# A change to a kernel

A Trainium2 kernel in Tile. Each change is traced through the code before it is run; then its result is given, and at the end why.

## The inputs

From the reference program:

~~~python
kernel_name = 'mk_decoder_preln_d4_seqx_r8_cc23e3'
~~~

The reference program's inputs, by name, type and shape:

~~~text
x: float32 [16, 100, 128]
ctx_768: float32 [16, 1444, 96]
mask_BxS_bf1: bool [16, 100]
mask_BxS2_bf1: bool [16, 1444]
L0_attn_ln_g: float32 [128]
L0_attn_ln_b: float32 [128]
L0_attn_w_qkv: float32 [384, 128]
L0_attn_b_qkv: float32 [384]
L0_attn_w_ent: float32 [1, 128]
L0_attn_b_ent: float32 [1]
L0_attn_w_out: float32 [128, 128]
L0_attn_b_out: float32 [128]
L0_xattn_Wq: float32 [128, 1024]
L0_xattn_Wk: float32 [96, 1024]
L0_xattn_Wv: float32 [96, 1024]
L0_xattn_Wo: float32 [1024, 128]
L0_xattn_bo: float32 [128]
L0_ffn_gate_w: float32 [128, 8]
L0_ffn_gate_b: float32 [8]
L0_ffn_w1: float32 [8, 128, 512]
L0_ffn_w3: float32 [8, 128, 512]
L0_ffn_w2: float32 [8, 512, 128]
L1_attn_w_attn: float32 [384, 128]
L1_attn_w_proj: float32 [128, 128]
L1_xattn_Wq: float32 [128, 128]
L1_xattn_bq: float32 [128]
L1_xattn_Wk: float32 [128, 96]
L1_xattn_bk: float32 [128]
L1_xattn_Wv: float32 [128, 96]
L1_xattn_bv: float32 [128]
L1_ffn_gate_w: float32 [16, 128]
L1_ffn_expert_bias: float32 [16]
L1_ffn_w1: float32 [16, 64, 128]
L1_ffn_b1: float32 [16, 64]
L1_ffn_w2: float32 [16, 128, 64]
L1_ffn_b2: float32 [16, 128]
L1_ffn_w3: float32 [16, 64, 128]
L1_ffn_b3: float32 [16, 64]
L1_ffn_sw1: float32 [128, 128]
L1_ffn_sb1: float32 [128]
L1_ffn_sw2: float32 [128, 128]
L1_ffn_sb2: float32 [128]
L1_ffn_sw3: float32 [128, 128]
L1_ffn_sb3: float32 [128]
L2_attn_q1_w: float32 [128, 128]
L2_attn_q2_w: float32 [128, 128]
L2_attn_k1_w: float32 [128, 128]
L2_attn_k2_w: float32 [128, 128]
L2_attn_v_w: float32 [256, 128]
L2_attn_c_w: float32 [128, 256]
L2_attn_subln_w: float32 [16]
L2_attn_lq1: float32 [8]
L2_attn_lk1: float32 [8]
L2_attn_lq2: float32 [8]
L2_attn_lk2: float32 [8]
L2_attn_bn_gamma: float32 [128]
L2_attn_bn_beta: float32 [128]
L2_xattn_wq: float32 [128, 128]
L2_xattn_bq: float32 [128]
L2_xattn_wk: float32 [96, 128]
L2_xattn_bk: float32 [128]
L2_xattn_wv: float32 [96, 128]
L2_xattn_bv: float32 [128]
L2_xattn_wo: float32 [128, 128]
L2_xattn_bo: float32 [128]
L2_ffn_router_w: float32 [8, 128]
L2_ffn_router_b: float32 [8]
L2_ffn_w1: float32 [8, 128, 512]
L2_ffn_b1: float32 [8, 512]
L2_ffn_w2: float32 [8, 512, 128]
L2_ffn_b2: float32 [8, 128]
L2_ffn_gamma: float32 [128]
L2_ffn_beta: float32 [128]
L3_attn_Wq: float32 [128, 128]
L3_attn_bq: float32 [128]
L3_attn_Wk: float32 [128, 128]
L3_attn_bk: float32 [128]
L3_attn_Wv: float32 [128, 128]
L3_attn_bv: float32 [128]
L3_attn_Wo: float32 [128, 128]
L3_attn_bo: float32 [128]
L3_xattn_Wq: float32 [128, 128]
L3_xattn_Wk: float32 [96, 128]
L3_xattn_Wv: float32 [96, 128]
L3_xattn_W_film_in: float32 [128, 256]
L3_xattn_b_film_in: float32 [256]
L3_xattn_W_film_out: float32 [128, 256]
L3_xattn_b_film_out: float32 [256]
L3_xattn_g_norm_in: float32 [128]
L3_xattn_b_norm_in: float32 [128]
L3_xattn_g_norm_out: float32 [128]
L3_xattn_b_norm_out: float32 [128]
L3_xattn_g_ffn: float32 [128]
L3_xattn_b_ffn: float32 [128]
L3_xattn_W1: float32 [128, 512]
L3_xattn_b1: float32 [512]
L3_xattn_W2: float32 [512, 128]
L3_xattn_b2: float32 [128]
L3_xattn_log_dt: float32 [128]
L3_xattn_A_re: float32 [128, 64]
L3_xattn_A_im: float32 [128, 64]
L3_xattn_C_re: float32 [128, 64]
L3_xattn_C_im: float32 [128, 64]
L3_xattn_D_skip: float32 [128]
L3_xattn_mod_gate: float32 []
L3_ffn_wg: float32 [8, 128]
L3_ffn_bg: float32 [8]
L3_ffn_Wgate: float32 [8, 512, 128]
L3_ffn_Wup: float32 [8, 512, 128]
L3_ffn_Wdown: float32 [8, 128, 512]
~~~

## The kernel

This version passes the check below. Parts that the changes do not touch are left out, as marked.

~~~python
import math
from contextlib import ExitStack
import numpy as np
import concourse.bass as bass
import concourse.tile as tile
from concourse import bass_utils, mybir
F32 = mybir.dt.float32
U8 = mybir.dt.uint8
AF = mybir.ActivationFunctionType
ALU = mybir.AluOpType
AX = mybir.AxisListType
PSUM = bass.MemoryType.PSUM
B, S, D = 16, 100, 128
NT = B * S
G4 = 4 * S
NG = B // 4
CK = 1444
CD = 96
CA = CD + 1
NCH = 12
CKP = NCH * 128
NH = 16
BIG = 1e30
MARK = -3e38
LAMBDA_INIT = 0.8 - 0.6 * math.exp(-0.3)
def _pack(parts, axis):
    at, n = {}, 0
    for name, a in parts:
        at[name] = (n, a.shape[axis])
        n += a.shape[axis]
    return np.ascontiguousarray(np.concatenate([a for _, a in parts], axis=axis)), at
def _layout(i):
    f = np.float32
    arr = {}
    row = lambda name: i[name].reshape(1, -1)
    col = lambda v: np.ascontiguousarray(v.reshape(-1, 128).T)
    ctx = i["ctx_768"]
    arr["ctxT"] = np.concatenate([ctx.transpose(0, 2, 1), np.ones((B, 1, CK), f)], axis=1)
    cn = np.zeros((B, CKP, CA), f)
    cn[:, :CK, :CD] = ctx
    cn[:, :CK, CD] = 1.0
# ... lines 42 to 47 stand in the diff
        ("l0_bo", row("L0_attn_b_out")), ("l0x_bo", row("L0_xattn_bo")), ("l0_bg", row("L0_ffn_gate_b")),
        ("l1_eb", row("L1_ffn_expert_bias")), ("l1_sb2", row("L1_ffn_sb2")),
        ("l2_sub", row("L2_attn_subln_w")),
        ("l2_lq1", row("L2_attn_lq1")), ("l2_lk1", row("L2_attn_lk1")),
        ("l2_lq2", row("L2_attn_lq2")), ("l2_lk2", row("L2_attn_lk2")),
        ("l2x_bo", row("L2_xattn_bo")), ("l2_b2", i["L2_ffn_b2"][0:1]),
        ("l2_gamma", row("L2_ffn_gamma")), ("l2_beta", row("L2_ffn_beta")),
        ("l3_bq", row("L3_attn_bq")), ("l3_bk", row("L3_attn_bk")), ("l3_bv", row("L3_attn_bv")),
        ("l3_bo", row("L3_attn_bo")), ("l3x_b2", row("L3_xattn_b2")),
        ("l3x_go", row("L3_xattn_g_norm_out")), ("l3x_bo", row("L3_xattn_b_norm_out")),
        ("l3_bg", row("L3_ffn_bg")), ("mg", i["L3_xattn_mod_gate"].reshape(1, 1)),
    ]
    arr["rowv"], rat = _pack(rows, 1)
    cols = [
        ("l0_g", col(i["L0_attn_ln_g"])), ("l0_b", col(i["L0_attn_ln_b"])),
        ("l0_bqk", col(i["L0_attn_b_qkv"][:256])),
        ("l1_b1", np.concatenate([col(i["L1_ffn_b1"]), col(i["L1_ffn_sb1"])], axis=1)),
        ("l1_b3", np.concatenate([col(i["L1_ffn_b3"]), col(i["L1_ffn_sb3"])], axis=1)),
        ("l2_bng", col(i["L2_attn_bn_gamma"])), ("l2_bnb", col(i["L2_attn_bn_beta"])),
        ("l2_b1", col(i["L2_ffn_b1"][0])),
        ("fi", col(i["L3_xattn_b_film_in"])), ("fo", col(i["L3_xattn_b_film_out"])),
        ("g_in", col(i["L3_xattn_g_norm_in"])), ("b_in", col(i["L3_xattn_b_norm_in"])),
        ("g_ffn", col(i["L3_xattn_g_ffn"])), ("b_ffn", col(i["L3_xattn_b_ffn"])),
        ("l3x_b1", col(i["L3_xattn_b1"])),
        ("log_dt", col(i["L3_xattn_log_dt"])), ("D", col(i["L3_xattn_D_skip"])),
        ("A_re", i["L3_xattn_A_re"]), ("A_im", i["L3_xattn_A_im"]),
        ("C_re", i["L3_xattn_C_re"]), ("C_im", i["L3_xattn_C_im"]),
    ]
    arr["colv"], cat = _pack(cols, 1)
    p, q = np.arange(128)[:, None], np.arange(128)[None, :]
    tri = np.where(p >= q, 0.0, -BIG)[:, :S]
    tri3 = np.where(p >= q, 5.0, -10000.0)[:, :S]
# ... lines 80 to 86 stand in the diff
    arr["cst"], kat = _pack([(n, np.asarray(a, f)) for n, a in consts], 1)
    wts = [
        ("l0_qkv", np.concatenate([i["L0_attn_w_qkv"], i["L0_attn_w_ent"]]).T), ("l0_out", i["L0_attn_w_out"].T),
        ("l0_gw", i["L0_ffn_gate_w"]),
        ("l1_qkv", i["L1_attn_w_attn"].T), ("l1_out", i["L1_attn_w_proj"].T), ("l1_gw", i["L1_ffn_gate_w"].T),
        ("l2_qk", np.concatenate([i["L2_attn_" + n] for n in ("q1_w", "q2_w", "k1_w", "k2_w")]).T),
        ("l2_v", i["L2_attn_v_w"].T),
        ("l2_c", i["L2_attn_c_w"].T.reshape(2, 128, 128).transpose(1, 0, 2).reshape(128, 256)),
        ("l2_w1", i["L2_ffn_w1"][0]),
        ("l2_w2", i["L2_ffn_w2"][0].reshape(4, 128, 128).transpose(1, 0, 2).reshape(128, 512)),
        ("l3_qkv", np.concatenate([i["L3_attn_Wq"], i["L3_attn_Wk"], i["L3_attn_Wv"]]).T),
        ("l3_out", i["L3_attn_Wo"].T),
        ("l3x_fi", i["L3_xattn_W_film_in"]), ("l3x_fo", i["L3_xattn_W_film_out"]),
        ("l3x_w1", i["L3_xattn_W1"]),
        ("l3x_w2", i["L3_xattn_W2"].reshape(4, 128, 128).transpose(1, 0, 2).reshape(128, 512)),
        ("l3_gw", i["L3_ffn_wg"].T),
    ]
    arr["wts"], wat = _pack(wts, 1)
    def heads(w, nh):
        d = w.shape[0] // nh
        return w.reshape(nh, d, w.shape[1]).transpose(1, 0, 2)
    def cross(tag, wqT, wk, wv, nh, bq, wo):
        d = wqT.shape[0] // nh
        parts = [("q", heads(wqT, nh).reshape(d, -1)), ("k", heads(wk.T, nh).reshape(d, -1))]
        if bq is not None:
            parts.append(("bq", np.ascontiguousarray(bq.reshape(nh, d).T)))
        if wo is not None:
            parts += [("v", heads(wv.T, nh).reshape(d, -1)), ("o", heads(wo, nh).reshape(d, -1))]
        arr[tag], at = _pack(parts, 1)
        return at
    z = lambda n: np.zeros((1, n), f)
    up = lambda w, b: np.concatenate([w, b.reshape(1, -1)])
# ... lines 119 to 123 left out
    arr["l1x_v"] = up(i["L1_xattn_Wv"].T, i["L1_xattn_bv"])
    qa, qb = np.zeros((128, 2, 4, 32), f), np.zeros((128, 2, 1), f)
    ka, va = np.zeros((CA, 2, 4, 32), f), np.zeros((CA, 2, 4, 32), f)
    hm, so = np.zeros((4, 32, 4), f), np.zeros((4, 32, 4, NH, 9), f)
    uk, uv = up(i["L2_xattn_wk"], i["L2_xattn_bk"]), up(i["L2_xattn_wv"], i["L2_xattn_bv"])
    for r in range(4):
        for a in range(4):
# ... lines 131 to 137 left out
            so[r, o + np.arange(9), a, h, np.arange(9)] = 1.0
    arr["l2x"], xat["l2x"] = _pack([
        ("q", qa.reshape(128, 256)), ("bq", qb.reshape(128, 2)), ("hm", hm.reshape(128, 4)),
        ("so", so.reshape(128, 576)), ("wo", i["L2_xattn_wo"])], 1)
    arr["l2xk"], xat["l2xk"] = _pack([("k", ka.reshape(CA, 256)), ("v", va.reshape(CA, 256))], 1)
    xat["l3x"] = cross("l3x", i["L3_xattn_Wq"].T, up(i["L3_xattn_Wk"], z(128)), None, 4, None, None)
    arr["l3x_v"] = i["L3_xattn_Wv"]
    def moe(wa, wb, wc):
        t = [w.transpose(1, 0, 2).reshape(128, -1) for w in (wa, wb)]
        t.append(wc.reshape(8, 4, 128, 128).transpose(2, 0, 1, 3).reshape(128, -1))
        return np.concatenate(t, axis=1)
    arr["l0f"] = moe(i["L0_ffn_w1"], i["L0_ffn_w3"], i["L0_ffn_w2"])
    arr["l3f"] = moe(i["L3_ffn_Wgate"].transpose(0, 2, 1), i["L3_ffn_Wup"].transpose(0, 2, 1),
                     i["L3_ffn_Wdown"].transpose(0, 2, 1))
    l1 = [np.concatenate([i["L1_ffn_" + a].reshape(1024, 128), i["L1_ffn_s" + a]]).T for a in ("w1", "w3")]
    w2 = np.concatenate([i["L1_ffn_w2"].transpose(0, 2, 1).reshape(1024, 128), i["L1_ffn_sw2"].T])
    l1.append(w2.reshape(9, 128, 128).transpose(1, 0, 2).reshape(128, -1))
    arr["l1f"] = np.concatenate(l1, axis=1)
    arr["l1_b2"] = i["L1_ffn_b2"]
    return {k: np.ascontiguousarray(v) for k, v in arr.items()}, rat, cat, kat, wat, xat
class Decoder:
    def __init__(self, tc, ctx, ins, at, out):
        self.tc, self.nc, self.ins, self.out = tc, tc.nc, ins, out
        self.rat, self.cat, self.kat, self.wat, self.xat = at
        nc = self.nc
        cp = self.cp = ctx.enter_context(tc.tile_pool(name="const", bufs=1))
        self.fw = ctx.enter_context(tc.tile_pool(name="fw", bufs=1))
        self.X = cp.tile([S, B, D], F32, name="X")
        nc.sync.dma_start(out=self.X, in_=ins["x"])
        def load(name, rows=128, eng=None):
            n = ins[name].shape[-1]
            t = cp.tile([rows, n], F32, name=f"{name}_sb")
            (eng or nc.sync).dma_start(out=t, in_=ins[name])
# ... lines 171 to 173 left out
        nr = ins["rowv"].shape[-1]
        self.rowv = cp.tile([S, nr], F32, name="rowv_sb")
        nc.scalar.dma_start(out=self.rowv, in_=ins["rowv"].to_broadcast([S, nr]))
        self.wts = load("wts")
        self.l1_b2 = load("l1_b2", 16)
        self.l1x_v = load("l1x_v", CA)
        self.l3x_v = load("l3x_v", CD)
        tm = cp.tile([S, B], U8, name="tm8")
        nc.scalar.dma_start(out=tm, in_=ins["tmask"])
        self.tm = cp.tile([S, B], F32, name="tm")
        nc.vector.tensor_copy(self.tm, tm)
        self.ident = self.k("ident")
# ... lines 186 to 193 left out
    def k(self, n):
        a, w = self.kat[n]
        return self.cst[:, a : a + w]
# ... lines 197 to 202 left out
    def w(self, n, lo=0, width=None):
        a, w = self.wat[n]
        return self.wts[:, a + lo : a + (w if width is None else lo + width)]
    def copy(self, out, in_):
        self.flip ^= 1
        if self.flip:
            self.nc.vector.tensor_copy(out, in_)
        else:
            self.nc.scalar.copy(out, in_)
    def ln(self, pool, src, dst, eps):
        nc = self.nc
        st = pool.tile([S, B, 6], F32, tag="ln_st", name="ln_st")
# ... lines 215 to 219 left out
        nc.scalar.activation(sd, mv[:, :, 1], AF.Sqrt, bias=self.eps[eps][:S])
        rs = pool.tile([S, B], F32, tag="ln_rs", name="ln_rs")
        nc.vector.reciprocal(rs, sd)
        for b in range(B):
            eng = nc.gpsimd if b % 2 else nc.vector
            eng.tensor_scalar(dst[:, b, :], src[:, b, :], mv[:, b, 0:1], rs[:, b : b + 1], ALU.subtract, ALU.mult)
    def turn(self, psp, src, dst, scale=None, bias=None):
        nc = self.nc
        for g in range(NG):
            ps = psp.tile([128, 512], F32, tag="ps", name="ps_turn")
            for j in range(4):
                nc.tensor.transpose(ps[:, j * S : (j + 1) * S], src[:, 4 * g + j, :], self.ident[:S, :S])
            o = dst[:, g * G4 : (g + 1) * G4]
            if scale is None:
                self.copy(o, ps[:, :G4])
            else:
                nc.vector.tensor_scalar(o, ps[:, :G4], scale, bias, ALU.mult, ALU.add)
    def add_rows(self, dst, row):
        self.nc.gpsimd.tensor_tensor(dst, dst, row.unsqueeze(1).to_broadcast([S, B, D]), ALU.add)
    def attn_scores(self, b, wp, psS, qT, kT, mask, mode):
# ... lines 240 to 269 left out
        nc.scalar.activation(
            sc.rearrange("p h k -> p (h k)"), sc.rearrange("p h k -> p (h k)"), AF.Exp,
            scale=(1.0 / 1.5 if mode == "clip" else 1.0),
        )
        return sc
    def attn_pv(self, wp, psT, psO, sc, va, dv):
        nc = self.nc
        pt = wp.tile([S, NH, S], F32, tag="pt", name="pt")
        for g in range(4):
            ps = psT.tile([128, 512], F32, tag="ps", name="ps_pt")
# ... lines 280 to 286 left out
        rs = wp.tile([S, NH], F32, tag="rs", name="rs")
# ... lines 288 to 292 left out
        ps = psT.tile([128, 512], F32, tag="ps", name="ps_ot")
# ... lines 294 to 305 left out
            ps = psp.tile([128, 512], F32, tag="ps", name="ps_proj")
# ... lines 307 to 314 left out
    def attn_pools(self, st):
        tc = self.tc
        wp = st.enter_context(tc.tile_pool(name="wp", bufs=2))
        w1 = st.enter_context(tc.tile_pool(name="w1", bufs=1))
        psS = st.enter_context(tc.tile_pool(name="psS", bufs=2, space=PSUM))
        psT = st.enter_context(tc.tile_pool(name="psT", bufs=2, space=PSUM))
        psO = st.enter_context(tc.tile_pool(name="psO", bufs=2, space=PSUM))
        return wp, w1, psS, psT, psO
    def l0_attn(self):
        nc = self.nc
        with ExitStack() as st:
            wp, w1, psS, psT, psO = self.attn_pools(st)
# ... lines 327 to 355 left out
    def attn_loop(self, wp, psS, psT, psO, qT, kT, mask, mode, va, wo, scale):
        nc = self.nc
        nxt = self.attn_scores(0, wp, psS, qT, kT, mask, mode)
        for b in range(B):
# ... lines 360 to 362 left out
            pv, rs = self.attn_pv(wp, psT, psO, sc, va[:, b], 8)
# ... lines 364 to 369 left out
        nc.vector.tensor_reduce(s, src, AX.X, ALU.add, apply_absolute_value=True)
        ones = w1.tile([128, 128], F32, tag="ones", name="ones")
        nc.vector.memset(ones, 1.0)
        ps = psO.tile([128, 512], F32, tag="po", name="ps_q")
# ... lines 374 to 385 left out
    def l1_attn(self):
        nc = self.nc
        with ExitStack() as st:
            wp, w1, psS, psT, psO = self.attn_pools(st)
# ... lines 390 to 399 left out
            for b in range(B):
# ... lines 401 to 403 left out
                self.copy(va[:, b, :, 0:8], ps[:S, :128].rearrange("p (h e) -> p h e", h=NH))
            self.attn_loop(wp, psS, psT, psO, qT, kT, self.k("tri")[:S], "add", va, wo, 1.0)
    def l2_attn(self):
        nc = self.nc
        with ExitStack() as st:
            wp, w1, psS, psT, psO = self.attn_pools(st)
            self.ln(w1, self.X, self.XN, 1e-5)
            self.turn(psT, self.XN, self.XT)
            XT = self.XT
            bst = w1.tile([128, NG, 6], F32, name="bst")
            for g in range(NG):
# ... lines 415 to 418 left out
            nc.scalar.activation(bsd, bmv[:, 1:2], AF.Sqrt, bias=self.eps[1e-5])
# ... lines 420 to 422 left out
            for g in range(NG):
                v = XT[:, g * G4 : (g + 1) * G4]
                nc.vector.tensor_scalar(v, v, bmv[:, 0:1], brs, ALU.subtract, ALU.mult)
                nc.gpsimd.tensor_scalar(v, v, self.c("l2_bnb"), None, ALU.add)
            t = []
            for j in range(4):
                d = w1.tile([128, NT], F32, name=f"qk{j}")
                self.project(psT, self.w("l2_qk", 128 * j, 128), XT, d, None, 1.0 / math.sqrt(8.0) if j < 2 else 1.0)
                t.append(d)
            va = w1.tile([S, B, NH, 17], F32, name="va")
            nc.gpsimd.memset(va[:, :, :, 16:17], 1.0)
            for b in range(B):
# ... lines 435 to 437 left out
                self.copy(va[:, b, :, 0:16], ps[:S, :256].rearrange("p (h e) -> p h e", h=NH))
            e = []
            for j in (1, 2):
                pr = w1.tile([S, 8], F32, name=f"lp{j}")
                nc.vector.tensor_tensor(pr, self.r(f"l2_lq{j}"), self.r(f"l2_lk{j}"), ALU.mult)
                sm = w1.tile([S, 1], F32, name=f"ls{j}")
                nc.vector.tensor_reduce(sm, pr, AX.X, ALU.add)
                nc.scalar.activation(sm, sm, AF.Exp)
                e.append(sm)
            nlam = w1.tile([S, 1], F32, name="nlam")
            nc.vector.tensor_tensor(nlam, e[1], e[0], ALU.subtract)
# ... lines 449 to 451 left out
            def scores(u):
                b, j = divmod(u, 2)
                return self.attn_scores(b, wp, psS, t[j], t[2 + j], None, "none")
            nxt = scores(0)
            for u in range(2 * B):
                b, j = divmod(u, 2)
                sc = nxt
                if u + 1 < 2 * B:
                    nxt = scores(u + 1)
                pv, rs = self.attn_pv(wp, psT, psO, sc, va[:, b], 16)
                if j == 0:
                    y1 = wp.tile([S, NH, 16], F32, tag="y1", name="y1")
                    nc.vector.tensor_tensor(y1, pv[:, :, 0:16], rs.unsqueeze(2).to_broadcast([S, NH, 16]), ALU.mult)
                    continue
                y = Y[:, b]
                nc.vector.tensor_scalar(rs, rs, nlam, None, ALU.mult)
                y2 = wp.tile([S, NH, 16], F32, tag="y2", name="y2")
                nc.vector.tensor_tensor(y2, pv[:, :, 0:16], rs.unsqueeze(2).to_broadcast([S, NH, 16]), ALU.mult)
# ... lines 470 to 473 left out
            nc.scalar.activation(ss, ss, AF.Sqrt, bias=self.eps[1e-5][:S], scale=1.0 / 16.0)
# ... lines 475 to 478 left out
            for b in range(B):
# ... lines 480 to 482 left out
                self.attn_out(b, wp, psT, psO, o.rearrange("p h e -> p (h e)"), self.w("l2_c"), 1.0)
    def l3_attn(self):
        nc = self.nc
        with ExitStack() as st:
            wp, w1, psS, psT, psO = self.attn_pools(st)
            self.ln(w1, self.X, self.XN, 1e-5)
            self.turn(psT, self.XN, self.XT)
# ... lines 490 to 492 left out
            qk = [w1.tile([S, B, NH, 8], F32, name=f"tm{j}") for j in range(2)]
# ... lines 494 to 497 left out
            for b in range(B):
# ... lines 499 to 501 left out
                for j, bias in enumerate(("l3_bq", "l3_bk", "l3_bv")):
                    d = va[:, b, :, 0:8] if j == 2 else qk[j][:, b]
                    nc.vector.tensor_tensor(d, v3(ps[:S, 128 * j : 128 * j + 128]), v3(self.r(bias)), ALU.add)
                for j in range(2):
                    sq = wp.tile([S, NH, 8], F32, tag="sq", name="sq")
                    nc.gpsimd.tensor_tensor(sq, qk[j][:, b], qk[j][:, b], ALU.mult)
                    nc.vector.tensor_reduce(ss[j][:, b, :], sq, AX.X, ALU.add)
            qkT = []
            for j in range(2):
# ... lines 511 to 516 left out
                for b in range(B):
                    nc.gpsimd.tensor_tensor(
                        qk[j][:, b], qk[j][:, b], rn[:, b, :].unsqueeze(2).to_broadcast([S, NH, 8]), ALU.mult
                    )
                d = w1.tile([128, NT], F32, name=f"qkT{j}")
                self.turn(psT, qk[j].rearrange("p b h e -> p b (h e)"), d)
                qkT.append(d)
            self.attn_loop(wp, psS, psT, psO, qkT[0], qkT[1], self.k("tri3")[:S], "clip", va, self.w("l3_out"), 0.5)
    def xattn_weights(self, tag, nh, d, scale, xw, psA):
        nc, at = self.nc, self.xat[tag]
        raw = self.fw.tile([128, 12288], F32, tag="big", name=f"{tag}_raw")
        n = self.ins[tag].shape[-1]
        nc.sync.dma_start(out=raw[:d, :n], in_=self.ins[tag])
        v = {}
        for key, (a, w) in at.items():
            v[key] = raw[:d, a : a + w].rearrange("p (h e) -> p h e", h=nh)
        wqk = xw.tile([128, nh, CA], F32, name=f"{tag}_wqk")
        for h0 in range(0, nh, 5):
            m = min(5, nh - h0)
            ps = psA.tile([128, 512], F32, tag="ps", name="ps_w")
            for j in range(m):
                nc.tensor.matmul(ps[:, j * CA : (j + 1) * CA], lhsT=v["q"][:, h0 + j, :], rhs=v["k"][:, h0 + j, :],
                                 start=True, stop=True)
            nc.scalar.mul(wqk[:, h0 : h0 + m, :].rearrange("p h e -> p (h e)"), ps[:, : m * CA], scale)
        cq = xw.tile([CA, nh], F32, name=f"{tag}_cq")
        if "bq" in v:
            ps = psA.tile([128, 512], F32, tag="ps", name="ps_w")
            for h in range(nh):
                nc.tensor.matmul(ps[:CA, h : h + 1], lhsT=v["k"][:, h, :], rhs=v["bq"][:, h, :], start=True, stop=True)
            nc.vector.tensor_scalar(cq, ps[:CA, :nh], scale, None, ALU.mult)
        else:
            nc.vector.memset(cq, 0.0)
        if "o" not in v:
            return wqk, cq, None
        wvo = xw.tile([CA, nh, D], F32, name=f"{tag}_wvo")
        for h0 in range(0, nh, 4):
            m = min(4, nh - h0)
            ps = psA.tile([128, 512], F32, tag="ps", name="ps_w")
            for j in range(m):
                nc.tensor.matmul(ps[:CA, j * D : (j + 1) * D], lhsT=v["v"][:, h0 + j, :], rhs=v["o"][:, h0 + j, :],
                                 start=True, stop=True)
            self.copy(wvo[:, h0 : h0 + m, :].rearrange("p h e -> p (h e)"), ps[:CA, : m * D])
        return wqk, cq, wvo
    def queries(self, b, nh, wqk, cq, wp, psA):
        nc = self.nc
        qk = wp.tile([CA, nh, S], F32, tag="qk", name="qk")
        for h0 in range(0, nh, 4):
            m = min(4, nh - h0)
            ps = psA.tile([128, 512], F32, tag="ps", name="ps_qk")
            for j in range(m):
                nc.tensor.matmul(ps[:CA, j * S : (j + 1) * S], lhsT=wqk[:, h0 + j, :],
                                 rhs=self.XT[:, b * S : (b + 1) * S], start=True, stop=True)
            nc.vector.tensor_tensor(
                qk[:, h0 : h0 + m, :], ps[:CA, : m * S].rearrange("p (h q) -> p h q", h=m),
                cq[:, h0 : h0 + m].unsqueeze(2).to_broadcast([CA, m, S]), ALU.add,
            )
        return qk
    def xattn(self, tag, nh, d, scale, bo, taps=False):
        nc, tc, ins = self.nc, self.tc, self.ins
        with ExitStack() as st:
            xw = st.enter_context(tc.tile_pool(name="xw", bufs=1))
            wp = st.enter_context(tc.tile_pool(name="wp", bufs=2))
            cx = st.enter_context(tc.tile_pool(name="cx", bufs=2))
            psS = st.enter_context(tc.tile_pool(name="psS", bufs=2, space=PSUM))
            psA = st.enter_context(tc.tile_pool(name="psA", bufs=2, space=PSUM))
            s4 = self.s4d_pools(st) if taps else None
            wqk, cq, wvo = self.xattn_weights(tag, nh, d, scale, xw, psA)
            if wvo is None:
                wvo = self.l1x_v.unsqueeze(1)
            P = []
            for j in range(2):
                t = xw.tile([128, CKP], F32, name=f"P{j}")
                nc.gpsimd.memset(t[:, CK:], 0.0)
                P.append(t)
            self.ln(xw, self.X, self.XN, 1e-5)
            self.turn(psA, self.XN, self.XT)
            if bo is not None:
                self.add_rows(self.X, bo)
            R = nh * S
            units = [(b, r0, min(128, R - r0)) for b in range(B) for r0 in range(0, R, 128)]
            N = len(units)
            ctx, qks, sts, pts, tts = {}, {}, {}, {}, {}
            def fetch(b):
                ct = cx.tile([CA, CK], F32, tag="ct", name="ct")
                nc.sync.dma_start(out=ct[:CD], in_=ins["ctxT"][b, :CD])
                nc.sync.dma_start(out=ct[CD:CA], in_=ins["ctxT"][b, CD:CA])
                cn = cx.tile([128, NCH, CA], F32, tag="cn", name="cn", bufs=3)
                nc.sync.dma_start(out=cn, in_=ins["ctxn"][b])
                ctx[b] = ct, cn
            def scores(u):
                b, r0, nr = units[u]
                if r0 == 0:
                    if b + 1 < B:
                        fetch(b + 1)
                    qks[b] = self.queries(b, nh, wqk, cq, wp, psA)
                q = qks[b].rearrange("p h q -> p (h q)")[:, r0 : r0 + nr]
                ps = psS.tile([128, CKP], F32, tag="s", name="ps_s")
                for n0 in range(0, CK, 512):
                    n1 = min(n0 + 512, CK)
                    nc.tensor.matmul(ps[:nr, n0:n1], lhsT=q, rhs=ctx[b][0][:, n0:n1], start=True, stop=True)
                nm = wp.tile([128, 1], F32, tag="nm", name="nm")
                nc.vector.tensor_reduce(nm[:nr], ps[:nr, :CK], AX.X, ALU.max, negate=True)
                nc.scalar.activation(P[u % 2][:nr, :CK], ps[:nr, :CK], AF.Exp, bias=nm[:nr])
                sts[u] = ps
            def turned(u):
                b, r0, nr = units[u]
                ps = sts.pop(u)
                pt = wp.tile([128, NCH, 128], F32, tag="pt", name="pt")
                p3 = ps.rearrange("p (c q) -> p c q", c=NCH)
                for c in range(NCH):
                    nc.tensor.transpose(p3[:, c, :nr], P[u % 2][:nr, c * 128 : (c + 1) * 128], self.ident[:nr, :nr])
                for g in range(3):
                    o, s = pt[:, 4 * g : 4 * g + 4, :nr], p3[:, 4 * g : 4 * g + 4, :nr]
                    if g == 1:
                        nc.vector.tensor_copy(o, s)
                    else:
                        nc.scalar.copy(o, s)
                pts[u] = pt
            def summed(u):
                b, r0, nr = units[u]
                pt, cn = pts.pop(u), ctx[b][1]
                ps = psA.tile([128, 512], F32, tag="ps", name="ps_t")
                for c in range(NCH):
                    nc.tensor.matmul(ps[:nr, :CA], lhsT=pt[:, c, :nr], rhs=cn[:, c, :],
                                     start=(c == 0), stop=(c == NCH - 1))
                rs = wp.tile([128, 1], F32, tag="rs", name="rs")
                nc.vector.reciprocal(rs[:nr], ps[:nr, CD:CA])
                tn = wp.tile([128, CA], F32, tag="tn", name="tn")
                nc.vector.tensor_scalar(tn[:nr], ps[:nr, :CA], rs[:nr], None, ALU.mult)
                pq = psA.tile([128, 512], F32, tag="ps", name="ps_tt")
                nc.tensor.transpose(pq[:CA, :nr], tn[:nr, :], self.ident[:nr, :nr])
                if r0 == 0:
                    tts[b] = wp.tile([CA, R], F32, tag="tt", name="tt")
                tt = tts[b]
                nc.vector.tensor_copy(tt[:, r0 : r0 + nr], pq[:CA, :nr])
                if r0 + nr == R:
                    po = psA.tile([128, 512], F32, tag="ps", name="ps_o")
                    for h in range(nh):
                        nc.tensor.matmul(po[:S, :D], lhsT=tt[:, h * S : (h + 1) * S], rhs=wvo[:, h, :],
                                         start=(h == 0), stop=(h == nh - 1))
                    nc.vector.tensor_tensor(self.X[:, b, :], po[:S, :D], self.X[:, b, :], ALU.add)
            fetch(0)
            for u in range(N + 2):
                if u < N:
                    scores(u)
# ... lines 662 to 667 left out
    def l2_xattn(self):
        nc, tc, ins = self.nc, self.tc, self.ins
        KC = 121
        keys = [(c, min(c + KC, CK)) for c in range(0, CK, KC)]
        NK, NB = len(keys), 3
        KW = 4 * KC
        wide = [(n, min(n + KW, CK)) for n in range(0, CK, KW)]
        NS, LEAD = 8 * NB, 4
        with ExitStack() as st:
            xw = st.enter_context(tc.tile_pool(name="xw", bufs=1))
            wp = st.enter_context(tc.tile_pool(name="wp", bufs=2))
            cx = st.enter_context(tc.tile_pool(name="cx", bufs=2))
            psS = st.enter_context(tc.tile_pool(name="psS", bufs=2, space=PSUM))
            psT = st.enter_context(tc.tile_pool(name="psT", bufs=2, space=PSUM))
            psO = st.enter_context(tc.tile_pool(name="psO", bufs=1, space=PSUM))
            def weights(tag, rows):
                n = ins[tag].shape[-1]
                t = xw.tile([rows, n], F32, name=f"{tag}_sb")
                nc.sync.dma_start(out=t, in_=ins[tag])
                return lambda k: t[:, self.xat[tag][k][0] : sum(self.xat[tag][k])]
            w, wk = weights("l2x", 128), weights("l2xk", CA)
            hm, bq = w("hm"), w("bq")
            two = lambda name: psS.tile([128, 2, 512], F32, tag="s", name=name)
            one = lambda name: psO.tile([128, 512], F32, tag="o", name=name)
            cts = {}
            def fetch(b):
                ct = cts[b] = cx.tile([CA, CK], F32, tag="ct", name="ct")
                nc.sync.dma_start(out=ct[:CD], in_=ins["ctxT"][b, :CD])
                nc.sync.dma_start(out=ct[CD:CA], in_=ins["ctxT"][b, CD:CA])
            fetch(0)
            fetch(1)
            self.ln(xw, self.X, self.XN, 1e-5)
            for g in range(NG):
                ps = psT.tile([128, 512], F32, tag="t", name="ps_turn")
                for j in range(4):
                    nc.tensor.transpose(ps[:, j * S : (j + 1) * S], self.XN[:, 4 * g + j, :], self.ident[:S, :S])
                self.copy(self.XT[:, g * G4 : (g + 1) * G4], ps[:, :G4])
# ... lines 705 to 707 left out
            for j in range(2):
                t = xw.tile([S, 2, 128], F32, name=f"MX{j}")
                nc.gpsimd.memset(t, 0.0)
                MX.append(t)
            Ks, Vs, q0s, q1s = {}, {}, {}, {}
            def queries(b, name, mx=None):
                ps = one("ps_q")
                for k in range(2):
                    o = ps[:, k * S : (k + 1) * S]
                    nc.tensor.matmul(o, lhsT=w("q")[:, 128 * k : 128 * k + 128], rhs=self.XT[:, b * S : (b + 1) * S],
                                     start=True, stop=mx is None)
                    if mx is not None:
                        nc.tensor.matmul(o, lhsT=mx[:, k, :], rhs=self.ident[:S, :S], start=False, stop=True)
                q = wp.tile([128, 4, S], F32, tag=name, name=name)
                nc.vector.scalar_tensor_tensor(
                    q[:, :3, :], ps[:, :S].unsqueeze(1).to_broadcast([128, 3, S]), bq[:, 0:1],
                    hm[:, :3].unsqueeze(2).to_broadcast([128, 3, S]), ALU.add, ALU.mult,
                )
                nc.vector.tensor_scalar(q[:, 3, :], ps[:, S : 2 * S], bq[:, 1:2], hm[:, 3:4], ALU.add, ALU.mult)
                return q
            def projections(b):
                if b >= 0:
                    ct = cts.pop(b)
                    V = Vs[b] = wp.tile([KC, NK, 256], F32, tag="V", name="V")
                    for c0 in range(0, NK, 2):
                        ps = one("ps_v")
                        for c in (c0, c0 + 1):
                            n0, n1 = keys[c]
# ... lines 736 to 750 left out
                for n0, n1 in wide:
                    K = wp.tile([128, 2, KW], F32, tag="K", name="K", bufs=7)
# ... lines 753 to 760 left out
            def maxima(b, i):
# ... lines 762 to 765 left out
                K = Ks[b][n]
                n0, n1 = wide[n]
# ... lines 768 to 780 left out
            def values(b, c, pt):
                n, V = keys[c][1] - keys[c][0], Vs[b]
                for k, cols in enumerate(blocks):
                    for r in range(0, 128, 32):
                        nc.tensor.matmul(O[r : r + 32, cols], lhsT=V[:n, c, 128 * k + r : 128 * k + r + 32],
                                         rhs=pt[:n, r // 32, cols], start=(c == 0 and k == 0), stop=(c == NK - 1),
                                         skip_group_check=True)
            done, pts = [], {}
            def attend(b, i):
                c, half = i // 2, 1 - i % 2
                n0, n1 = keys[c]
                if i % 2 == 0:
                    pts[b, c] = wp.tile([KC, 4, G4], F32, tag="pt", name="pt", bufs=3)
                pt, K, at = pts[b, c], Ks[b][c // 4], KC * (c % 4)
# ... lines 795 to 805 left out
            def after(b):
# ... lines 807 to 814 left out
                rs = wp.tile([S, NH], F32, tag="rs", name="rs")
# ... lines 816 to 819 left out
                pt = one("ps_ot")
# ... lines 821 to 853 left out
        ps = psM.tile([128, 512], F32, tag="ps", name="ps_lg")
# ... lines 855 to 872 left out
    def share(self, v, ne, w1, name, eps=0.0):
        nc = self.nc
        sm = w1.tile([S, B], F32, name=f"{name}_sm")
# ... lines 876 to 883 left out
    def top2(self, v, ne, w1):
        nc = self.nc
        rev = self.k("rev")[:S, 16 - ne : 16].unsqueeze(1).to_broadcast([S, B, ne])
        sel, cur = None, v
        for j in range(2):
# ... lines 889 to 897 left out
            if j == 0:
                sel = f
# ... lines 900 to 904 left out
    def ffn_pools(self, st):
        tc = self.tc
        w1 = st.enter_context(tc.tile_pool(name="w1", bufs=1))
        wp = st.enter_context(tc.tile_pool(name="wp", bufs=2))
        psG = st.enter_context(tc.tile_pool(name="psG", bufs=2, space=PSUM))
        psM = st.enter_context(tc.tile_pool(name="psM", bufs=2, space=PSUM))
        psO = st.enter_context(tc.tile_pool(name="psO", bufs=2, space=PSUM))
# ... lines 912 to 919 left out
    def moe(self, wt, gw, bg, on_probs):
        nc = self.nc
        with ExitStack() as st:
# ... lines 923 to 927 left out
            if on_probs:
                e = self.share(e, 8, w1, "pr")
                sel = self.top2(e, 8, w1)
            else:
                sel = self.top2(lg, 8, w1)
# ... lines 933 to 937 left out
            pend = None
# ... lines 939 to 948 left out
            for g in range(NG):
                xt = self.XT[:, g * G4 : (g + 1) * G4]
                for ex in range(8):
# ... lines 952 to 964 left out
                    pend = g, ex, h
            down(*pend)
    def l1_ffn(self, wt):
        nc = self.nc
        with ExitStack() as st:
# ... lines 970 to 977 left out
            sel = self.top2(lg, 16, w1)
# ... lines 979 to 982 left out
                ps = psM.tile([128, 512], F32, tag="ps", name="ps_gt")
# ... lines 984 to 1000 left out
            for g in range(NG):
                cols = slice(g * G4, (g + 1) * G4)
                h = wp.tile([128, 9, G4], F32, tag="h", name="h")
                for c in range(9):
# ... lines 1005 to 1011 left out
                    nc.scalar.activation(sl, pg[:, :G4], AF.Silu, bias=self.c("l1_b1", c))
                    nc.vector.scalar_tensor_tensor(h[:, c, :], pu[:, :G4], self.c("l1_b3", c), sl, ALU.add, ALU.mult)
                    if c < 8:
                        pb = psM.tile([128, 512], F32, tag="ps", name="ps_gb")
# ... lines 1016 to 1018 left out
    def l2_ffn(self):
        nc = self.nc
        with ExitStack() as st:
# ... lines 1022 to 1025 left out
            for g in range(NG):
                h = wp.tile([128, 4, G4], F32, tag="h", name="h")
                for c in range(4):
# ... lines 1029 to 1031 left out
                    nc.scalar.activation(h[:, c, :], pg[:, :G4], AF.Relu, bias=self.c("l2_b1", c))
# ... lines 1033 to 1042 left out
    def add_affine(self, z, g, b):
        nc = self.nc
        self.add_rows(self.X, self.r(b))
        for j in range(NG):
# ... lines 1047 to 1050 left out
    def s4d_pools(self, st):
        self.kern = self.cp.tile([128, S], F32, name="kern")
        return (st.enter_context(self.tc.tile_pool(name="s4", bufs=1)),
                st.enter_context(self.tc.tile_pool(name="s4w", bufs=2)))
    def s4d_kernel(self, p, pw):
        nc, kern = self.nc, self.kern
        V, NS = nc.vector, 64
        t = lambda n: p.tile([128, NS], F32, name=n)
        are, aim = self.c("A_re", 0, NS), self.c("A_im", 0, NS)
        cre, cim = self.c("C_re", 0, NS), self.c("C_im", 0, NS)
        dt = p.tile([128, 1], F32, name="dt")
        nc.scalar.activation(dt, self.c("log_dt"), AF.Exp)
# ... lines 1063 to 1066 left out
        nc.scalar.activation(ea, a, AF.Exp)
        lim, tn, e1, e2, near = t("lim"), t("tn"), t("e1"), t("e2"), t("near")
        V.tensor_scalar(lim, a, -1.0, 1.0, ALU.max, ALU.min)
        V.tensor_tensor(near, lim, a, ALU.is_equal)
        nc.scalar.activation(tn, lim, AF.Tanh, scale=0.5)
# ... lines 1072 to 1082 left out
        c2 = float(np.float32(2.0 * math.pi - c1))
# ... lines 1084 to 1091 left out
        nc.scalar.activation(sn, th, AF.Sin, scale=0.5)
        nc.scalar.activation(cs, ab, AF.Sin, scale=-0.5, bias=half)
# ... lines 1094 to 1107 left out
        def cmul(o, x, y, n):
# ... lines 1109 to 1113 left out
            V.tensor_tensor(o[0], u[0], u[1], ALU.subtract)
# ... lines 1115 to 1120 left out
        nm = p.tile([128, 1, 2, NS], F32, name="nm")
        cmul(at(nm, 0, 1), (one(cre), one(cim)), (one(z1), one(zi)), 1)
# ... lines 1123 to 1130 left out
        cmul(at(gt, 0, 1), at(nm, 0, 1), at(inv, 0, 1), 1)
# ... lines 1132 to 1151 left out
            g = gt[:, i].rearrange("p r n -> p (r n)").unsqueeze(1).to_broadcast([128, 10, 2 * NS])
            nc.gpsimd.tensor_tensor(pr, bt.rearrange("p j r n -> p j (r n)"), g, ALU.mult)
            V.tensor_reduce(kern[:, 10 * i : 10 * i + 10], pr, AX.X, ALU.add)
    def l3_xattn(self):
        nc, tc, ins = self.nc, self.tc, self.ins
        with ExitStack() as outer:
            lp = outer.enter_context(tc.tile_pool(name="lp", bufs=1))
            CT = lp.tile([128, NT], F32, name="CT")
            if self.kern is None:
                with ExitStack() as st:
                    self.s4d_kernel(*self.s4d_pools(st))
            kern = self.kern
            with ExitStack() as st:
# ... lines 1165 to 1231 stand in the diff
                                         start=(c == 0), stop=(c == NCH - 1))
                    cc = wp.tile([CD, S], F32, tag="cc", name="cc")
                    nc.scalar.copy(cc, pc[:CD, :S])
# ... lines 1235 to 1250 stand in the diff
                x0 = w1.tile([S, B, D], F32, name="x0")
                self.ln(w1, self.XN, x0, 1e-5)
                x1 = w1.tile([128, B, S], F32, name="x1")
                self.turn(psM, x0, fl(x1), self.c("g_in"), self.c("b_in"))
                mg = w1.tile([128, 1], F32, name="mg")
                a, _ = self.rat["mg"]
                nc.sync.dma_start(out=mg, in_=ins["rowv"][:, a : a + 1].to_broadcast([128, 1]))
                def film(wname, bname, v):
                    sb = w1.tile([128, 2], F32, name=f"{bname}_sb")
                    nc.vector.tensor_scalar(sb, self.c(bname, 0, 2), mg, None, ALU.mult)
                    nc.vector.tensor_scalar(sb[:, 0:1], sb[:, 0:1], 1.0, None, ALU.add)
                    for g in range(NG):
                        cols = slice(g * G4, (g + 1) * G4)
                        m = []
                        for j, tg in enumerate(("pg", "pu")):
# ... lines 1266 to 1269 left out
                            nc.scalar.activation(s, ps[:, :G4], AF.Identity, scale=mg, bias=sb[:, j : j + 1])
                            m.append(s)
# ... lines 1272 to 1283 left out
                for g in range(NG):
                    ps = psM.tile([128, 512], F32, tag="ps", name="ps_y")
                    for j in range(4):
                        nc.tensor.transpose(ps[:S, j * D : (j + 1) * D], y[:, 4 * g + j, :], self.ident)
# ... lines 1288 to 1292 left out
                for g in range(NG):
                    h = wp.tile([128, 4, G4], F32, tag="h", name="h")
                    for c in range(4):
# ... lines 1296 to 1298 left out
                        nc.scalar.activation(h[:, c, :], pg[:, :G4], AF.Gelu, bias=self.c("l3x_b1", c))
# ... lines 1300 to 1308 left out
    def run(self, layers):
# ... lines 1310 to 1333 left out
        for g in range(NG):
            b = slice(4 * g, 4 * g + 4)
            self.nc.sync.dma_start(out=self.out[:, b, :], in_=self.X[:, b, :])
def build(arrays, at, layers=range(12)):
    import concourse.bacc as bacc
    nc = bacc.Bacc("TRN2", target_bir_lowering=False, num_devices=1)
    ins = {
# ... lines 1341 to 1344 left out
    with tile.TileContext(nc) as tc, ExitStack() as ctx:
        Decoder(tc, ctx, ins, at, out).run(layers)
    return nc
def kernel(**inputs):
# ... lines 1349 to 1351 left out
    return np.ascontiguousarray(r.results[0]["out_x"].transpose(1, 0, 2))
~~~

## The check

Each version is built for the chip and then run in the instruction-level simulator with its race detector on. The run must end, and the outputs must be finite and agree with the reference within bounds. A version can fail by a data race, a semaphore race, a deadlock, NaN or inf, wrong values, a read of memory that it has not written, or a refusal by the build. The simulator fills memory that was never written with NaN and refuses most reads of bytes that still belong to an earlier tile. Tile gives a tile its slot at its first write; tiles of one tag take their slots in the order in which the code first writes them, while other ready work may be reordered; a deadlock over slots is found when the kernel is built.

## Change 1, to the kernel above

~~~diff
--- before.py
+++ after.py
@@ -42,6 +42,10 @@
     arr["ctxn"] = cn.reshape(B, NCH, 128, CA).transpose(0, 2, 1, 3)
     arr["x"] = i["x"].transpose(1, 0, 2)
     arr["tmask"] = i["mask_BxS_bf1"].T.copy().view(np.uint8)
+    tm = i["mask_BxS_bf1"].view(np.uint8)
+    own = tm[:, np.arange(384) % S].reshape(B, 3, 128).transpose(2, 0, 1).reshape(128, 3 * B)
+    rest = tm[4 * np.arange(NG)[None, :] + np.arange(128)[:, None] // 32, 68 + np.arange(128)[:, None] % 32]
+    arr["tmr"] = np.concatenate([own, rest], axis=1)
     arr["vmask"] = i["mask_BxS2_bf1"].view(np.uint8)
     rows = [
         ("l0_bv", np.concatenate([i["L0_attn_b_qkv"][256:], i["L0_attn_b_ent"]]).reshape(1, -1)),
@@ -80,7 +84,13 @@
     e = np.arange(16)[:, None, None]
     sel = np.zeros((128, 8, 128))
     sel[:16] = e == 2 * np.arange(8)[None, :, None] + (np.arange(128) // 64)[None, None, :]
+    tok = np.zeros((128, 4, S))
+    tok[np.arange(384) % 128, np.arange(384) // 128, np.arange(384) % S] = 1.0
+    for r in range(16, 128):
+        if r % 32 >= 16:
+            tok[r, 3, 68 + r % 32] = 1.0
     consts = [
+        ("tok", tok.reshape(128, -1)),
         ("ident", (p == q)), ("hmask", p // 8 == np.arange(NH)[None, :]), ("tri", tri), ("tri3", tri3),
         ("rev", np.broadcast_to(16.0 - np.arange(16), (128, 16))), ("sel", sel.reshape(128, -1)),
     ]
@@ -1165,67 +1175,83 @@
                 xw = st.enter_context(tc.tile_pool(name="xw", bufs=1))
                 wp = st.enter_context(tc.tile_pool(name="wp", bufs=2))
                 cx = st.enter_context(tc.tile_pool(name="cx", bufs=2))
-                psS = st.enter_context(tc.tile_pool(name="psS", bufs=2, space=PSUM))
+                psS = st.enter_context(tc.tile_pool(name="psS", bufs=1, space=PSUM))
+                psT = st.enter_context(tc.tile_pool(name="psT", bufs=1, space=PSUM))
                 psA = st.enter_context(tc.tile_pool(name="psA", bufs=2, space=PSUM))
                 wqk, cq, _ = self.xattn_weights("l3x", 4, 32, 1.0 / math.sqrt(32.0), xw, psA)
                 nc.vector.memset(cq[CD:CA, :], 1.0)
                 self.ln(xw, self.X, self.XN, 1e-5)
                 self.turn(psA, self.XN, self.XT)
-                tm4 = xw.tile([S, B], F32, name="tm4")
-                nc.vector.tensor_scalar(tm4, self.tm, 0.25, None, ALU.mult)
-                AM = []
-                for j in range(2):
-                    t = xw.tile([S, CKP], F32, name=f"AM{j}")
+                NU = 3
+                t8 = xw.tile([128, NU * B + NG], U8, name="tmr8")
+                nc.sync.dma_start(out=t8, in_=ins["tmr"])
+                tmr = xw.tile([128, NU * B + NG], F32, name="tmr")
+                nc.vector.tensor_copy(tmr, t8)
+                nc.vector.tensor_scalar(tmr, tmr, 0.25, None, ALU.mult)
+                sel = self.k("tok").rearrange("p (u q) -> p u q", u=NU + 1)
+                EX = []
+                for j in range(4):
+                    t = xw.tile([128, CKP], F32, name=f"EX{j}")
                     nc.gpsimd.memset(t[:, CK:], 0.0)
-                    AM.append(t)
-                ctx = {}
+                    EX.append(t)
+                ctx, qks, acc = {}, {}, {}
                 def fetch(b):
-                    ct = cx.tile([CA, CK], F32, tag="ct", name="ct")
+                    ct = cx.tile([CA, CK], F32, tag="ct", name="ct", bufs=5)
                     nc.sync.dma_start(out=ct[:CD], in_=ins["ctxT"][b, :CD])
                     vm = cx.tile([CA, CK], U8, tag="vm", name="vm")
                     nc.sync.dma_start(out=vm[CD:CA], in_=ins["vmask"][b : b + 1])
                     nc.gpsimd.tensor_scalar(ct[CD:CA], vm[CD:CA], -1.0, BIG, ALU.add, ALU.mult)
-                    cn = cx.tile([128, NCH, CA], F32, tag="cn", name="cn", bufs=3)
+                    ctx[b] = ct
+                def keys(b):
+                    cn = cx.tile([128, NCH, CA], F32, tag="cn", name="cn")
                     nc.sync.dma_start(out=cn, in_=ins["ctxn"][b])
-                    ctx[b] = ct, cn
-                def head(b, h, qk):
-                    ct, am = ctx[b][0], AM[b % 2]
+                    return cn
+                def scores(g, b, u):
                     ps = psS.tile([128, CKP], F32, tag="s", name="ps_s")
+                    rest = [(j, 4 * g + j) for j in range(4)] if b is None else [(None, b)]
                     for n0 in range(0, CK, 512):
                         n1 = min(n0 + 512, CK)
-                        nc.tensor.matmul(ps[:S, n0:n1], lhsT=qk[:, h, :], rhs=ct[:, n0:n1], start=True, stop=True)
-                    s = ps[:S, :CK]
-                    wk = wp.tile([S, CK], F32, tag="wk", name="wk")
-                    m8 = wp.tile([S, 4, 8], F32, tag="m8", name="m8")
+                        for j, bb in rest:
+                            q = qks[bb].rearrange("p h q -> p (h q)")
+                            if j is None:
+                                o, q = ps[:, n0:n1], q[:, 128 * u : 128 * u + 128]
+                            else:
+                                o, q = ps[32 * j : 32 * j + 32, n0:n1], q[:, 4 * S - 32 :]
+                            nc.tensor.matmul(o, lhsT=q, rhs=ctx[bb][:, n0:n1], start=True, stop=True)
+                    return ps
+                def weigh(ps, ex, tm, u):
+                    s = ps[:, :CK]
+                    wk = wp.tile([128, CK], F32, tag="wk", name="wk")
+                    m8 = wp.tile([128, 4, 8], F32, tag="m8", name="m8")
+                    nm = wp.tile([128, 1], F32, tag="nm", name="nm")
                     cur = s
                     for j in range(4):
                         nc.vector.max(m8[:, j, :], cur)
+                        if j == 0:
+                            nc.gpsimd.tensor_scalar(nm, m8[:, 0, 0:1], -1.0, None, ALU.mult)
+                            nc.scalar.activation(ex[:, :CK], s, AF.Exp, bias=nm)
                         nc.vector.match_replace(wk, m8[:, j, :], cur, MARK)
                         cur = wk
-                    nm = wp.tile([S, 1], F32, tag="nm", name="nm")
-                    nc.vector.tensor_scalar(nm, m8[:, 0, 0:1], -1.0, None, ALU.mult)
-                    ex = wp.tile([S, CK], F32, tag="ex", name="ex")
-                    nc.scalar.activation(ex, s, AF.Exp, bias=nm)
-                    sm = wp.tile([S, 1], F32, tag="sm", name="sm")
-                    nc.vector.scalar_tensor_tensor(ex, wk, MARK, ex, ALU.is_equal, ALU.mult, accum_out=sm)
+                    e8 = wp.tile([128, 32], F32, tag="e8", name="e8")
+                    sm = wp.tile([128, 1], F32, tag="sm", name="sm")
+                    nc.scalar.activation(e8, m8.rearrange("p a b -> p (a b)"), AF.Exp, bias=nm, accum_out=sm)
+                    nc.scalar.activation(wk, wk, AF.Exp, bias=nm)
+                    nc.gpsimd.tensor_tensor(ex[:, :CK], ex[:, :CK], wk, ALU.subtract)
                     nc.vector.scalar_tensor_tensor(sm, m8[:, 0, 0:1], -0.5 * BIG, sm, ALU.is_gt, ALU.mult)
-                    rs = wp.tile([S, 1], F32, tag="rs", name="rs")
+                    rs = wp.tile([128, 1], F32, tag="rs", name="rs")
                     nc.vector.reciprocal(rs, sm)
-                    nc.vector.tensor_tensor(rs, rs, tm4[:, b : b + 1], ALU.mult)
-                    if h == 0:
-                        nc.scalar.activation(am[:, :CK], ex, AF.Copy, scale=rs)
-                    else:
-                        nc.scalar.activation(ex, ex, AF.Copy, scale=rs)
-                        nc.gpsimd.tensor_tensor(am[:, :CK], am[:, :CK], ex, ALU.add)
-                def mean(b):
-                    am, cn = AM[b % 2], ctx[b][1]
-                    ps = psS.tile([128, CKP], F32, tag="s", name="ps_am")
-                    p3 = ps.rearrange("p (c q) -> p c q", c=NCH)
+                    rw = wp.tile([128, S], F32, tag="rw%d" % (u == NU), name="rw")
+                    nc.gpsimd.tensor_scalar(rw, sel[:, u, :], rs, tm, ALU.mult, ALU.mult)
+                    return rw
+                def gather(b, ex, rw, r0, r1, first, last):
+                    if first:
+                        acc[b] = psT.tile([128, 3, 512], F32, tag="m", name="ps_m")
                     for c in range(NCH):
-                        nc.tensor.transpose(p3[:, c, :S], am[:, c * 128 : (c + 1) * 128], self.ident[:S, :S])
+                        nc.tensor.matmul(acc[b][:, c // 4, (c % 4) * S : (c % 4 + 1) * S], lhsT=ex[r0:r1, c * 128 : (c + 1) * 128],
+                                         rhs=rw[r0:r1], start=first and c % 4 == 0, stop=last, skip_group_check=True)
+                def mean(b, cn):
                     pt = wp.tile([128, NCH, S], F32, tag="pt", name="pt", bufs=1)
-                    for g in range(3):
-                        nc.scalar.copy(pt[:, 4 * g : 4 * g + 4, :], p3[:, 4 * g : 4 * g + 4, :S])
+                    nc.scalar.copy(pt.rearrange("p (g c) q -> p g (c q)", g=3), acc.pop(b)[:, :, : 4 * S])
                     pc = psA.tile([128, 512], F32, tag="ps", name="ps_c")
                     for c in range(NCH):
                         nc.tensor.matmul(pc[:CD, :S], lhsT=cn[:, c, :CD], rhs=pt[:, c, :],
@@ -1235,16 +1261,50 @@
                     pd = psA.tile([128, 512], F32, tag="ps", name="ps_ct")
                     nc.tensor.matmul(pd[:, :S], lhsT=self.l3x_v, rhs=cc, start=True, stop=True)
                     nc.scalar.copy(CT[:, b * S : (b + 1) * S], pd[:, :S])
-                fetch(0)
-                for b in range(B):
-                    if b + 1 < B:
-                        fetch(b + 1)
-                    qk = self.queries(b, 4, wqk, cq, wp, psA)
-                    for h in range(4):
-                        head(b, h, qk)
-                        if h == 1 and b > 0:
-                            mean(b - 1)
-                mean(B - 1)
+                units = []
+                for g in range(NG):
+                    units.append((g, None, NU))
+                    units += [(g, b, u) for b in range(4 * g, 4 * g + 4) for u in range(NU)]
+                for b in range(4):
+                    fetch(b)
+                pend, left, nx, cns = None, {}, 0, {}
+                def begin(i):
+                    g, b, u = units[i]
+                    if b is None:
+                        for bb in range(4 * g, 4 * g + 4):
+                            qks[bb] = self.queries(bb, 4, wqk, cq, wp, psA)
+                    elif u == 0 and b + 4 < B:
+                        pass
+                    return scores(g, b, u)
+                ps = begin(0)
+                for i, (g, b, u) in enumerate(units):
+                    ex = EX[2 + g % 2] if b is None else EX[nx % 2]
+                    tm = tmr[:, NU * B + g : NU * B + g + 1] if b is None else tmr[:, NU * b + u : NU * b + u + 1]
+                    rw = weigh(ps, ex, tm, u)
+                    if b is None:
+                        left[g] = ex, rw
+                    else:
+                        nx += 1
+                        if u == 0:
+                            cns[b] = keys(b)
+                        if u == NU - 1 and b + 4 < B:
+                            fetch(b + 4)
+                    if i + 1 < len(units):
+                        ps = begin(i + 1)
+                    if pend is not None:
+                        b0, u0, ex0, rw0 = pend
+                        gather(b0, ex0, rw0, 0, 128, u0 == 0, False)
+                        if u0 == NU - 1:
+                            j = b0 % 4
+                            gather(b0, *left[b0 // 4], 32 * j, 32 * j + 32, False, True)
+                            mean(b0, cns.pop(b0))
+                        pend = None
+                    if b is not None:
+                        pend = b, u, ex, rw
+                b0, u0, ex0, rw0 = pend
+                gather(b0, ex0, rw0, 0, 128, False, False)
+                gather(b0, *left[b0 // 4], 96, 128, False, True)
+                mean(b0, cns.pop(b0))
             with ExitStack() as st:
                 w1, wp, psG, psM, psO = self.ffn_pools(st)
                 fl = lambda a: a.rearrange("p b t -> p (b t)")
~~~

### Trace

1. Hunks in order.
- Host: `tmr` [128, 52] U8, made of `own` (48 columns) and `rest` (4 columns).
- Host: constant `tok` [128, 4, 100] joins `cst`, adding 400 columns.
- Pools: `psS` goes to bufs=1, and `psT` (bufs=1) is new. `tm4` and `AM` give way to `tmr8`, `tmr` and `EX0..3` [128, 1536]. Tag `ct` gets bufs=5, `cn` gets 2 slots. `scores`, `weigh` and `gather` replace `head` and the transposes. New tags are `e8`, `rw0`, `rw1` and `m`. Tag `ex` is gone.
- Loop: 52 units, 13 per group: one rest unit, then 4 batches × 3.

2. PSUM. Tag `s` [128, 1536] fp32 is 3 banks × 1 slot. Tag `m` [128, 3, 512] is 3 banks. `psA` is 2 banks. The total is 8, which fits exactly.

3. SBUF growth per partition. `EX` takes 24576 B against 12288 B for `AM` (+12288). `ct` grows by 3 × 5776 (+17328). `cn` loses one slot (−4656). Tag `ex` goes (−11552). `rw` adds 1600, `cst` adds 1600, `tmr` about 260, `e8` 256. The net is about +17 KiB in this phase and +1600 B in every phase. The loads of the persistent tiles are partly left out, so the total cannot be formed.

4. Row mapping. Row r of the 400 (h q) rows holds token r % 100. Units u = 0..2 cover rows 0..383, and `tok[r%128, r//128, r%S]` and `own` index them alike. The rest unit takes `q[:, 4 * S - 32 :]`, rows 368..399, which is head 3, tokens 68..99, matching `68 + r % 32`. Rows 368..383 are already counted by u = 2, and `if r % 32 >= 16` leaves their `tok` rows at zero. Each row counts once.

5. Softmax values. `ex = exp(s - max) - exp(wk - max)` is exactly zero where `wk` equals `s`. At the 32 replaced places it is exp(s − max), since exp of `MARK` is 0. `sm` sums exp over `m8`, the same 32 values. `tmr` carries the 0.25. The matmul `lhsT=ex, rhs=rw` sums rows into [keys, tokens], the transposed head mean. Columns 1444..1535 of `EX` are zeroed by the memset, and later writes stop at `:CK`. The `is_gt`/`reciprocal` pair stands unchanged. If a batch had every key masked, `sm` would be 0 and `rs` inf, and this needs an input property that the printed lines do not show.

6. Accumulation flags in `gather`. `start=first and c % 4 == 0` starts once per bank, at c = 0, 4, 8. Chunks c % 4 = 1..3 write disjoint columns of that bank with the bits just cleared, so they overwrite. Units 1, 2 and the rest gather add. The Trainium skill (PSUM — Partial Sum Buffer) names this idiom as working: one `first_mm` per bank and quadrant, with disjoint columns. `mean` reads only `[:, :, : 4 * S]`, all of it written.

7. Row tiles in one bank? For u0 = 2, `gather(b0, ex0, rw0, 0, 128, ...)` issues 12 matmuls with 128 contraction rows. Directly after it, `gather(b0, *left[b0 // 4], 32 * j, 32 * j + 32, False, True)` issues 12 matmuls with `lhsT=ex[32j:32j+32]` into the same three banks and all four quadrants. These are row tile (32j, 0) with 32 rows, following the full 128-row tile. Both groups are TensorE writes to one PSUM tile, `acc[b]`. Tile gives two TensorE instructions queue order only, and that order is not enough across row tiles. No other engine's access lies between the two groups to force a semaphore: `left` was computed units earlier, and its inputs are long complete. The Trainium skill (PSUM — Partial Sum Buffer) states that different row tiles cannot access one bank at the same time and that software must synchronise them. Its measurement concerns row tiles of one tiling mode. Here the modes differ and the rows overlap, because the full tile includes rows 32j..32j+31. The skill does not say whether that pair is safe, so the suspicion stays open. It is first met at b0 = 0 (rows 0..31), in iteration i = 4, and again at b0 = 1 with rows 32..63.

8. Rest `scores`. The four matmuls per 512-column block share row tile 0 (`lhsT` from partition 0, 97 rows). They write quadrants `32 * j` of one bank as column tiles, and each has its own `start=True` in its own quadrant. Column tiles on disjoint partitions may share a bank.

9. Two readers of `ps`? Inside the loop, `nc.scalar.activation(ex[:, :CK], s, ...)` is traced between the VectorE `max` and `match_replace`, which also read `s`. Tile's bank tracker serialises any two engines on the same bank of a tensor, which closes the collision. The GpSimd operands `m8`, `ex`, `wk`, `sel`, `rs` and `tmr` are all in SBUF, and `rs` and `tm` are both fp32.

10. Slots of `qk`. `queries` allocates `wp.tile([CA, nh, S], F32, tag="qk", name="qk")`, and `wp` has `bufs=2` with no override. `begin(0)` runs `for bb in range(4 * g, 4 * g + 4): qks[bb] = self.queries(...)`, which creates four tiles: qk0, qk1, qk2 and qk3. qk0 takes slot 0 and qk1 takes slot 1. The first write of qk2 needs one of them released. qk0 is released after the `scores` of units 1..3, and qk1 after those of units 4..6.

11. The cycle. Tag `s` has one slot, and its tiles are first written in code order: unit 0, then unit 1. The `ps_s` of unit 0 is written by matmuls j = 0..3, and j = 2 reads `qks[2]`. It is released only after `weigh` reads `ps[:, :CK]` on all 128 partitions. So the release of ps0 needs qk2, qk2 needs the release of qk0 or qk1, and that release needs ps1 or ps4 to be written. ps1 needs the single slot that ps0 holds. No reordering of ready work breaks this chain, and a second slot for `s` would not have held units 1..3 either. The old loop kept one `qk` live per batch, so two slots sufficed there. This is a deadlock over slots, found when the kernel is built.

12. Remaining tags. `ct` has 5 slots: fetches 0..3 take four, and `fetch(4)` at unit 3 takes the fifth. `fetch(5)` at unit 6 needs ct0, whose last reader is unit 3. `rw1` and `EX[2 + g % 2]` alternate by group, and group g's last use follows the rest unit of g + 1 by one step, so two slots are enough. `cn` for b is read by `mean(b)` at the u = 0 iteration of b + 1, or at the rest unit, so at most two tiles are live. `m` is released by the copy in `mean(b)` before `gather` of b + 1 begins.

13. Weighing. The `qk` cycle of steps 10 and 11 holds on every schedule and arises at the build, in the first unit of `l3_xattn`. The row-tile conflict of step 7 is only possible and would show in a run, which comes later. A refusal for SBUF space (step 3) or for a new operand form could come earlier, but the printed lines do not establish one. The forecast is a deadlock over the `qk` and `s` slots.

Verdict before the run: it deadlocks (chance of passing: 3 in 100).

### Result

The version deadlocked.

~~~text
DeadlockException: Deadlock detected!
Tile qk_28691 (needed by I-28697, InstTensorTensor from kernel.py::579) is waiting for a slot of tag 'qk' (without tag= or offset=, a tile's tag is its name) of pool 'wp' (bufs=2); all of that tag's slots are held by qk_28677, qk_28684.
Tile ps_s_28741 (needed by I-28742, InstMatmult from kernel.py::1220) is waiting for a slot of tag 's' of pool 'psS' (bufs=1); all of that tag's slots are held by ps_s_28705.
Tile ct_28994 (needed by I-28995, InstDMACopy from kernel.py::1200) is waiting for a slot of tag 'ct' (without tag= or offset=, a tile's tag is its name) of pool 'cx' (bufs=5); all of that tag's slots are held by ct_28657, ct_28662, ct_28667, ct_28672, ct_28837.
Tile cn_29038 (needed by I-29039, InstDMACopy from kernel.py::1207) is waiting for a slot of tag 'cn' (without tag= or offset=, a tile's tag is its name) of pool 'cx' (bufs=2); all of that tag's slots are held by cn_28768, cn_28881.
Tile vm_29310 (needed by I-29311, InstDMACopy from kernel.py::1202) is waiting for a slot of tag 'vm' (without tag= or offset=, a tile's tag is its name) of pool 'cx' (bufs=2); all of that tag's slots are held by vm_28996, vm_29153.
If the tiles on a line above must be live at the same time, raise bufs= for their tag or give some of them another tag.
  line 1410, in kernel: nc = build(arrays, at)
  line 1405, in build: with tile.TileContext(nc) as tc, ExitStack() as ctx:
~~~

## Trying a fix

Steps 10 and 11 found it: `qk_28691` is qk2, blocked by qk0 and qk1 (`qk_28677`, `qk_28684`, bufs=2), and `ps_s_28741` is unit 1, blocked by unit 0's `ps_s_28705`. Four `qk` slots are needed; cutting `ct` to four pays their space.

~~~diff
--- before.py
+++ after.py
@@ -568,7 +568,7 @@
             self.copy(wvo[:, h0 : h0 + m, :].rearrange("p h e -> p (h e)"), ps[:CA, : m * D])
         return wqk, cq, wvo
-    def queries(self, b, nh, wqk, cq, wp, psA):
-        nc = self.nc
-        qk = wp.tile([CA, nh, S], F32, tag="qk", name="qk")
+    def queries(self, b, nh, wqk, cq, wp, psA, bufs=2):
+        nc = self.nc
+        qk = wp.tile([CA, nh, S], F32, tag="qk", name="qk", bufs=bufs)
         for h0 in range(0, nh, 4):
             m = min(4, nh - h0)
@@ -1197,5 +1197,5 @@
                 ctx, qks, acc = {}, {}, {}
                 def fetch(b):
-                    ct = cx.tile([CA, CK], F32, tag="ct", name="ct", bufs=5)
+                    ct = cx.tile([CA, CK], F32, tag="ct", name="ct", bufs=4)
                     nc.sync.dma_start(out=ct[:CD], in_=ins["ctxT"][b, :CD])
                     vm = cx.tile([CA, CK], U8, tag="vm", name="vm")
@@ -1273,5 +1273,5 @@
                     if b is None:
                         for bb in range(4 * g, 4 * g + 4):
-                            qks[bb] = self.queries(bb, 4, wqk, cq, wp, psA)
+                            qks[bb] = self.queries(bb, 4, wqk, cq, wp, psA, bufs=4)
                     elif u == 0 and b + 4 < B:
                         pass
~~~

Four `qk` slots hold a whole group; the next group's queries follow every `scores` of the old one. `fetch(b + 4)` likewise follows the last `scores` that reads `ct` of b, so four `ct` slots close no cycle. The space is +3200 B for `qk` and −5776 B for `ct`. The row-tile pair of step 7 and the new numerics, hidden so far, remain the main risk, so a pass is likely but not sure. Chance of passing: 77 in 100.

The patched version passed the check.

The build and the run confirm that with four `qk` slots and four `ct` slots the deadlock is gone, beside the single `s` slot; the patched version was not run on a chip. The patch cures the fault. By the reasoning of step 12 the cut of `ct` to four slots was not needed for that, though five `ct` slots were not run beside four `qk` slots, and no run shows that space required it. It gives up the fifth slot: `fetch(4)` now waits for the release of batch 0's `ct`.

## Why change 1 failed

The rule is Tile's slot rule, which the message states in the line that begins "If the tiles on a line above": tiles of one tag that must be live together need as many slots.

Before the change, the unmodified `queries` line without `bufs=` was safe because each `qk` was fully read by its own four `head` calls, which needed no later `qk`.

On a chip. The build stops while the instructions are being ordered, so no program exists and nothing reaches a chip.

On a chip. The build stops while the instructions are being ordered, so no program exists and nothing reaches a chip.

The trace in hindsight. Steps 10 and 11 decided it and hold. The remark in step 11 on a second `s` slot was not tested by a run.

The space total that step 3 left open depends on left-out lines, and the all-masked case of step 5 on unprinted inputs. The message reports no refusal for space; the passing run had, before padding, 2576 B per partition less in this phase than the failing version, and its outputs were finite. The patched version keeps both `gather` calls of step 7 unchanged, so the simulator accepts that row-tile pair; the hardware question raised there stays open.

To carry over. When a change gathers tiles from several loop trips into one consumer, count how many tiles of each tag are live at that consumer and compare the count with `bufs`. Include tags allocated inside unchanged helpers such as `queries`.
